# A change to a kernel

A Trainium2 kernel in raw Bass. Each change is traced through the code before it is run; then its result is given, and at the end why.

## The inputs

From the reference program:

~~~python
kernel_name = 'mk_hybrid_d1_jaxref_r8_64ae17'
~~~

The reference program's inputs, by name, type and shape:

~~~text
L0_attn_a_x: float32 [32, 256, 128]
L0_attn_a_W_attn: float32 [384, 128]
L0_attn_a_b_attn: float32 [384]
L0_attn_a_W_proj: float32 [128, 128]
L0_attn_a_b_proj: float32 [128]
L0_attn_b_w_cq: float32 [128, 96]
L0_attn_b_g_qnorm: float32 [96]
L0_attn_b_w_dq_nope: float32 [96, 512]
L0_attn_b_w_dq_rope: float32 [96, 1024]
L0_attn_b_w_ckv: float32 [128, 32]
L0_attn_b_g_kvnorm: float32 [32]
L0_attn_b_w_dk_nope: float32 [32, 512]
L0_attn_b_w_dv: float32 [32, 512]
L0_attn_b_w_krope: float32 [128, 64]
L0_attn_b_w_imp: float32 [128, 1]
L0_attn_b_w_selk: float32 [128, 1536]
L0_attn_b_w_selv: float32 [128, 512]
L0_attn_b_w_wink: float32 [128, 1536]
L0_attn_b_w_winv: float32 [128, 512]
L0_attn_b_w_gate: float32 [128, 3]
L0_attn_b_w_proj: float32 [512, 128]
L0_ffn_w_gate: int32 [384, 128]
L0_ffn_w_up: int32 [384, 128]
L0_ffn_w_down: int32 [128, 384]
~~~

## The kernel

This version passes the check below. Parts that the changes do not touch are left out, as marked.

~~~python
from contextlib import ExitStack
import numpy as np
import concourse.bass as bass
from concourse import mybir
F32 = mybir.dt.float32
BF16 = mybir.dt.bfloat16
I32 = mybir.dt.int32
ALU = mybir.AluOpType
ACT = mybir.ActivationFunctionType
AX_X = mybir.AxisListType.X
NSEQ, T, C = 32, 256, 128
TURNS = NSEQ + 1
P = 128
TB = T // P
H = 16
DA = C // H
HID = 384
HC = HID // P
QL, KVL = 96, 32
NOPE, ROPE, VD = 32, 64, 32
DB = NOPE + ROPE
KEEP = 32
G = 4
NG = H // G
SA, SB = 64, DB
PARTS = 6
KA = PARTS * DA
SMALL = QL + KVL + ROPE + 3
KR, GT = QL + KVL, QL + KVL + ROPE
BIG = -1e30
FFN_SCALE = 1.0 / 127.0
LN_EPS, RMS_EPS = 1e-5, 1e-6
def steps(text):
    return [(w.split(":")[0], int(w.split(":")[1]) if ":" in w else 0) for w in text.split()]
ORDER = steps("""
    A_norm B_t1:0 B_rank B_w:0 B_w:1 A_xT B_w:2 B_w:3 B_t1:1 A_qkv:0 B_wT:0 B_pos B_pv1:0 B_w:4 A_qkv:1
    B_wT:1 B_sel A_split:0 B_w:5 B_wT:2 B_w:6 B_t1:2 B_wT:3 A_split:1 B_w:7 B_wT:4 B_wT:5 B_vw:0 B_pv1:1
    A_turn:0 A_turn:1 B_max3:0 A_turn:2 A_turn:3 B_wT:6 B_wT:7 B_t1:3 B_vw:1 A_turn:4 A_turn:5
    B_max3:1 B_pv1:2 A_turn:6 A_turn:7 B_ks:0 B_max3:2 B_ks:1 A_max:0 B_pv1:3 B_ks:2 B_max3:3 B_ks:3
    A_max:1 B_vs B_m3 A_max:2 B_ksT A_max:3 B_s2:0 A_m B_s2:1
    B_t3:0 A_t:0 B_p2:0 B_pv3:0 A_t:1 A_pv:0 B_p2:1 A_t:2 A_pv:1 B_pv2:0 A_t:3 A_pv:2 B_pv2:1 B_t3:1 A_pv:3
    B_pv2:2 B_pv2:3 B_t3:2 A_yT B_pv3:1 A_out F0_norm B_t3:3 F0_xT B_pv3:2 B_keep F0_h:0 F0_h:1 B_pv3:3
    F0_h:2 B_oT:0 B_oT:1 F0_out B_norm B_out F1_norm B_xT B_small B_imp F1_xT B_gate B_rms F1_h:0 B_nT F1_h:1
    B_q:0 F1_h:2 B_kv:0 B_q:1 B_kv:1 B_krope B_k1r:0 B_k1r:1 F1_out
    B_q:2 B_qT:0 B_kv:2 B_q:3 B_qT:1 B_k1T:0 B_k1T:2 B_kv:3 B_q:4 B_qT:2 B_k1T:1 B_k1T:3 B_q:5 B_qT:3
    B_max1:0 B_q:6 B_k1T:4 B_qT:4 B_k1T:5 B_q:7 B_qT:5 B_max1:1 B_k1T:6 B_k1T:7 B_qT:6 B_max1:2 B_qT:7 B_max1:3 B_m1
""")
_HEADS = dict(A_max=3, B_max1=3, B_max3=3, B_s2=1)
_T = dict(A_t=3, B_t1=3, B_t3=3)
_PV = dict(A_pv=1, B_pv1=1, B_pv2=1, B_pv3=1)
_ACT = "A_xT A_turn A_yT F0_xT B_xT B_small B_imp B_nT B_m1 B_m3 B_kv B_qT B_k1T B_vw B_wT B_sel B_ksT B_p2 B_oT F1_xT"
_DVE = "A_qkv A_m A_out F0_h F0_out B_gate B_q B_w B_pos B_ks B_vs B_out F1_h F1_out"
MISC_BY = {**dict.fromkeys(_ACT.split(), "act"), **dict.fromkeys(_DVE.split(), "dve")}
_NORM = dict(A_norm=1, F0_norm=1, B_norm=1, F1_norm=1)
GIVES = {
# ... lines 56 to 63 left out
    "low_left": {"A_m": 1}, "shift_set": {"A_m": 1},
    "tanh": {"F0_h": 1, "F1_h": 1},
    "roped": dict(B_q=1, B_w=1, B_ks=1), "krope": {"B_krope": 1}, "k1_full": {"B_k1r": 1},
    "z_exp": {"B_gate": 1}, "picked": {"B_rank": 1}, "onehot": {"B_pos": 1},
    "p2": {"B_s2": 1}, "summed": {"B_pv2": 1, "B_pv3": 1},
}
CHAINS = {"dve_step": 68, "pool_step": 6}
def begun(sem, step):
    return sum(GIVES[sem].get(name, 0) for name, _ in ORDER[:ORDER.index(step)])
def done(sem, name, n=0):
    return begun(sem, (name, n)) + GIVES[sem][name]
PER_TURN = {sem: sum(gives.get(name, 0) for name, _ in ORDER) for sem, gives in GIVES.items()} | CHAINS
MISC_STEPS = [step for step in ORDER if step[0] in MISC_BY]
PV_STEPS = [step for step in ORDER if step[0] in ("A_pv", "B_pv1", "B_pv3")]
RING = 4
RING_STEPS = [step for step in ORDER if step[0] in ("B_q", "B_w")]
def ring_of(name, n):
    return RING_STEPS.index((name, n)) % RING
AHEAD = {"misc_act": 1, "misc_dve": 1, "stored": 16}
def build(nc, a, out):
    ctx = ExitStack()
    with ctx:
        def sb(name, shape, dt=F32):
            return ctx.enter_context(nc.sbuf_tensor(name, shape, dt))
        def bank(name):
            return ctx.enter_context(nc.psum_tensor(name, [P, 512], F32))
# ... lines 90 to 93 left out
        before = sb("before", [P, TB, T])
# ... lines 95 to 121 left out
        idle_p = sb("idle_p", [P, 4])
        x0 = sb("x0", [P, TB, C])
        x1 = sb("x1", [P, TB, C])
        x2 = sb("x2", [P, TB, C])
# ... lines 126 to 134 left out
        xn_b = sb("xn_b", [P, TB, C])
        xnT_b = sb("xnT_b", [P, T])
# ... lines 137 to 142 left out
        negs_a = sb("negs_a", [P, TB, P])
        negs_b = sb("negs_b", [P, TB, P])
# ... lines 145 to 156 left out
        small = sb("small", [P, TB, SMALL])
        imp = sb("imp", [P, T])
# ... lines 159 to 163 left out
        onehot = sb("onehot", [P, TB, KEEP])
# ... lines 165 to 167 left out
        gate = sb("gate", [P, 3])
        square_sum = sb("square_sum", [P, 4])
        nrm = sb("nrm", [P, TB, P])
        nT = sb("nT", [P, T])
# ... lines 172 to 177 left out
        qT = sb("qT", [P, H, T])
        k1T = sb("k1T", [P, H, T])
# ... lines 180 to 182 left out
        v1 = sb("v1", [P, TB, H, VD + 1])
# ... lines 184 to 197 left out
        s = {name: ctx.enter_context(nc.semaphore(f"s_{name}"))
             for name in (*PER_TURN, "c_loaded", "w_turned", "w_copied", "set_dve", "set_pool")}
        def at(i, sem, n):
            return s[sem], i * PER_TURN[sem] + n + AHEAD.get(sem, 0)
        def halves(ap):
            return ap.bitcast(BF16)[:, 1::2]
        USES = {
# ... lines 205 to 208 left out
        def misc_of(name, n=0):
            return misc[begun("misc_full", (name, n)) % 2]
        def emptied(name, n=0):
            return f"misc_{MISC_BY[name]}", done(f"misc_{MISC_BY[name]}", name, n)
        def bank_heads(g, t):
            return (range(G * g, G * g + G), P) if t == 0 else (range(G * g + 2 * t - 2, G * g + 2 * t), T)
        def half_of_probs(t_name, g):
            return begun("sk_full", (t_name, g)) // 3 % 2
        TURNED = [
# ... lines 218 to 221 left out
        LOADED = [
# ... lines 223 to 243 left out
        def of_tokens(ap):
            return ap.rearrange("(n p) c -> p n c", p=P)
        block = ctx.enter_context(nc.Block())
        @block.sync
        def _(sp):
# ... lines 249 to 256 left out
            def load(n):
                sp.dma_start(x0[:, :, :], of_tokens(a["L0_attn_a_x"][n, :, :])).then_inc(s["x_loaded"], 16)
            def store(i):
                sp.wait_ge(*at(i, *emptied("F1_out")))
                sp.dma_start(of_tokens(out[i - 1, :, :]), y[:, :, :]).then_inc(s["stored"], 16)
            load(0)
            sp.wait_ge(*at(0, "x_used", 1))
# ... lines 264 to 271 left out
            store(NSEQ)
            sp.wait_ge(*at(TURNS, "stored", 0))
        @block.tensor
        def _(pe):
# ... lines 276 to 287 left out
            with pe.Fori(0, TURNS) as i:
                def fill(name, n=0):
                    m = begun("misc_full", (name, n))
                    if m >= 2:
                        pe.wait_ge(*at(i, *emptied(*MISC_STEPS[m - 2])))
                    else:
                        pe.wait_ge(*at(i, "misc_act", 0))
                        pe.wait_ge(*at(i, "misc_dve", 0))
                    return misc[m % 2]
                def filled(mm):
                    mm.then_inc(s["misc_full"], 1)
                def taken(name, n=0):
                    pe.wait_ge(*at(i, *emptied(name, n)))
                def carry_waits():
                    pe.ldweights(ident_h[:, :], tile_position=(0, 0))
                def turn_tokens(name, src, sem=None, count=0):
                    b = fill(name)
                    if sem:
                        pe.wait_ge(*at(i, sem, count))
                    for tb in range(TB):
                        mm = pe.transpose(b[:, tb * P:(tb + 1) * P], src[:, tb, :], ident[:, :])
                    filled(mm)
# ... lines 310 to 324 left out
                def t_scores(g, use):
                    k = use["kt"]
                    for t in range(3):
                        n = begun("sk_full", (use["t"], g)) + t
                        if n >= 2:
                            pe.wait_ge(*at(i, "probs", n - 1))
                        b = sk[n % 2]
                        hs, w = bank_heads(g, t)
                        kb = int(t == 0)
                        for j, h in enumerate(hs):
                            cols = b[:, j * w:(j + 1) * w]
                            pe.matmul(cols, use["key"][0:k, h, kb * P:(kb + 1) * P], use["q"][0:k, h, T - w:T],
                                      start=(j == 0), stop=False, skip_group_check=True)
                        diagonal = b[:, :].rearrange("p (j w) -> p j w", w=w)[:, :, 0:P]
                        pe.matmul(diagonal, ident_h[:, :], mask_k[:, :].unsqueeze(1).broadcast_to((P, len(hs), P)),
                                  start=False, stop=True, skip_group_check=True).then_inc(s["sk_full"], 1)
                def pv_bank(name, g):
                    n = begun("ob_full", (name, g))
                    if n >= 2:
                        pe.wait_ge(*at(i, "ob_used", n - 1))
                    return ob[n % 2]
# ... lines 346 to 361 left out
                def project_heads(name, n, g, lhsT, w, rows):
                    b = fill(name, n)
                    filled(pe.matmul(b[0:rows, 0:G * DB], lhsT, w[:, G * g:G * g + G, :], start=True, stop=True))
                def turn_heads(name, n, src):
                    for j in range(G):
                        mm = pe.transpose(misc_of(name, n)[0:DB, j * P:(j + 1) * P], src(j), ident[:, :])
                    filled(mm)
                def turn_roped(name, n, source):
                    fill(name, n)
                    pe.wait_ge(*at(i, "roped", done("roped", source, n)))
                    turn_heads(name, n, lambda j: full[:, ring_of(source, n), j, :])
                def hidden(f, c):
                    b = fill(f"F{f}_h", c)
                    if c == 0:
                        taken(f"F{f}_xT")
                    pe.matmul(b[:, 0:T], wgate[:, c * P:(c + 1) * P], xnT[:, :], start=True, stop=True)
                    filled(pe.matmul(b[:, T:2 * T], wup[:, c * P:(c + 1) * P], xnT[:, :], start=True, stop=True))
                def ffn_out(f):
                    b = fill(f"F{f}_out")
                    taken(f"F{f}_h", HC - 1)
                    for tb in range(TB):
                        for c in range(HC):
                            mm = pe.matmul(b[:, tb * P:(tb + 1) * P], hT[:, c, tb * P:(tb + 1) * P],
                                           wdown[:, c * C:(c + 1) * C], start=(c == 0), stop=(c == HC - 1))
                    filled(mm)
                def a_qkv(tb):
                    b = fill("A_qkv", tb)
                    taken("A_xT")
                    filled(pe.matmul(b[:, 0:3 * C], xnT[:, tb * P:(tb + 1) * P], wqkv[:, :], start=True, stop=True))
# ... lines 391 to 400 left out
                def a_max(g):
                    if g == 0:
                        taken("A_turn", 7)
                    max_scores("A_max", g, USES["A"])
                def a_t(g):
                    if g == 0:
                        pe.wait_ge(*at(i, "shift_set", 1))
                    t_scores(g, USES["A"])
                def a_out(_):
                    b = fill("A_out")
                    taken("A_yT")
                    for tb in range(TB):
                        mm = pe.matmul(b[:, tb * P:(tb + 1) * P], yaT[:, tb * P:(tb + 1) * P], wout[:, :],
                                       start=True, stop=True)
                    filled(mm)
                def b_small(_):
                    b = fill("B_small")
                    taken("B_xT")
                    for tb in range(TB):
                        mm = pe.matmul(b[:, tb * SMALL:(tb + 1) * SMALL], xnT_b[:, tb * P:(tb + 1) * P], wsmall[:, :],
                                       start=True, stop=True)
                    filled(mm)
                def b_imp(_):
                    b = fill("B_imp")
                    filled(pe.matmul(b[:, 0:T], wimp_all[:, :], xnT_b[:, :], start=True, stop=True))
                def b_gate(_):
                    b = fill("B_gate")
                    taken("B_small")
                    for tb in range(TB):
                        mm = pe.matmul(b[:, 0:3], mean_of[:, :], small[:, tb, GT:SMALL], start=(tb == 0), stop=(tb == 1))
                    filled(mm)
                def b_q(n):
                    g, tb = n // 2, n % 2
                    if n == 0:
                        taken("B_nT")
                    project_heads("B_q", n, g, nT[0:QL, tb * P:(tb + 1) * P], wq, P)
                def b_kv(n):
                    tb, is_v = n // 2, n % 2
                    b = fill("B_kv", n)
                    filled(pe.matmul(b[:, :], nT[QL:P, tb * P:(tb + 1) * P],
                                     wkv[QL:P, is_v, :, :].rearrange("p h d -> p (h d)"), start=True, stop=True))
                def b_k1T(n):
                    g, tb = n // 2, n % 2
                    fill("B_k1T", n)
                    taken("B_kv", 2 * tb)
                    pe.wait_ge(*at(i, "k1_full", tb + 1))
                    turn_heads("B_k1T", n, lambda j: k1full[:, tb, G * g + j, :])
                def b_w(n):
                    g, tb = n // 2, n % 2
                    project_heads("B_w", n, g, xnT_b[:, tb * P:(tb + 1) * P], wwink, P)
                def b_vw(tb):
                    b = fill("B_vw", tb)
                    filled(pe.matmul(b[:, :], xnT_b[:, tb * P:(tb + 1) * P], wwinv[:, :, :].rearrange("p h d -> p (h d)"),
                                     start=True, stop=True))
                def b_pos(_):
                    b = fill("B_pos")
                    pe.wait_ge(*at(i, "picked", 1))
                    pe.matmul(b[:, 0:1], before_k[:, :], keep[:, 0:1], start=True, stop=True)
                    pe.matmul(b[:, 1:2], ones[:, :], keep[:, 0:1], start=True, stop=False)
                    filled(pe.matmul(b[:, 1:2], before_k[:, :], keep[:, 1:2], start=False, stop=True))
                def b_sel(_):
                    b = fill("B_sel")
                    pe.wait_ge(*at(i, "onehot", 1))
                    for tb in range(TB):
                        mm = pe.matmul(b[:, 0:KEEP], xn_b[:, tb, :], onehot[:, tb, :], start=(tb == 0), stop=(tb == 1))
                    filled(mm)
                def b_ks(g):
                    if g == 0:
                        taken("B_sel")
                    project_heads("B_ks", g, g, xselT[:, :], wselk, KEEP)
                def b_vs(_):
                    b = fill("B_vs")
                    for j in range(G):
                        mm = pe.matmul(b[KEEP * j:KEEP * (j + 1), 0:NG * VD], xselT[:, :], wselv[:, j::G, :],
                                       start=True, stop=True)
                    filled(mm)
                def b_ksT(_):
                    b = fill("B_ksT")
                    pe.wait_ge(*at(i, "roped", done("roped", "B_ks", NG - 1)))
                    carry_waits()
                    for h in range(H):
                        mm = pe.transpose(b[0:DB, h * KEEP:(h + 1) * KEEP], ksfull[:, h, :], ident[0:KEEP, 0:KEEP])
                    filled(mm)
                def b_s2(tb):
                    if tb == 0:
                        taken("B_ksT")
                    n = begun("sq_full", ("B_s2", tb))
                    pe.wait_ge(*at(i, "sq_used", n - 1))
                    for h in range(H):
                        mm = pe.matmul(sq[n % 2][:, h * KEEP:(h + 1) * KEEP], qT[0:DB, h, tb * P:(tb + 1) * P],
                                       ksT[:, h, :], start=True, stop=True)
                    mm.then_inc(s["sq_full"], 1)
                def b_p2(tb):
                    b = fill("B_p2", tb)
                    pe.wait_ge(*at(i, "p2", tb + 1))
                    for g in range(NG):
                        mm = pe.transpose(b[:, g * P:(g + 1) * P],
                                          part[:, 1, tb, G * g:G * g + G, :].rearrange("p h d -> p (h d)"), ident[:, :])
                    filled(mm)
# ... lines 500 to 509 left out
                def b_max3(g):
                    taken("B_wT", 2 * g + 1)
                    max_scores("B_max3", g, USES["3"])
                def b_max1(g):
                    taken("B_qT", 2 * g + 1)
                    taken("B_k1T", 2 * g + 1)
                    max_scores("B_max1", g, USES["1"])
                def b_t3(g):
                    if g == 0:
                        taken("B_m3")
                    t_scores(g, USES["3"])
                def b_t1(g):
                    if g == 0:
                        pe.wait_ge(*at(i, "misc_act", 0))
                    t_scores(g, USES["1"])
                def b_pv3(g):
                    if g == 0:
                        taken("B_vw", 1)
                    pv("B_pv3", g, USES["3"])
                def b_oT(tb):
                    b = fill("B_oT", tb)
                    if tb == 0:
                        pe.wait_ge(*at(i, "summed", PER_TURN["summed"]))
                    for n in range(NG):
                        mm = pe.transpose(b[:, n * P:(n + 1) * P],
                                          part[:, 0, tb, G * n:G * n + G, :].rearrange("p h d -> p (h d)"), ident[:, :])
                    filled(mm)
                def b_out(_):
                    b = fill("B_out")
                    taken("B_oT", 1)
                    for tb in range(TB):
                        for n in range(NG):
                            mm = pe.matmul(b[:, tb * P:(tb + 1) * P], oT[:, n, tb * P:(tb + 1) * P], wproj[:, n, :],
                                           start=(n == 0), stop=(n == NG - 1))
                    filled(mm)
# ... lines 545 to 570 left out
        def _(act):
            for n, (name, integer, dst, k) in enumerate(TURNED):
                act.wait_ge(s["w_turned"], n + 1)
                act.activation(dst[:, :], misc[0][:, 0:k * P], ACT.Copy).then_inc(s["w_copied"], 1)
            act.activation(idle[:, 0:1], ident[:, 0:1], ACT.Copy).then_inc(s["misc_act"], AHEAD["misc_act"])
            with act.Fori(0, TURNS) as i:
                def empty(name, n, dst, src):
                    act.wait_ge(*at(i, "misc_full", done("misc_full", name, n)))
                    act.activation(dst, src(misc_of(name, n)), ACT.Copy).then_inc(s["misc_act"], 1)
                def tokens_out(name, dst):
                    empty(name, 0, dst[:, :], lambda b: b[:, 0:T])
                def heads_out(name, n, dst):
                    g, tb = n // 2, n % 2
                    empty(name, n, dst[0:DB, G * g:G * g + G, tb * P:(tb + 1) * P],
                          lambda b: b[0:DB, :].rearrange("p (j t) -> p j t", t=P))
                def shifts_out(name):
                    empty(name, 0, qT[SB:P, :, :], lambda b: b[SB:P, 0:T].unsqueeze(1).broadcast_to((P - SB, H, T)))
                def values_out(name, n, dst):
                    empty(name, n, dst, lambda b: b[:, :].rearrange("p (h d) -> p h d", h=H))
                def exps(g, use):
                    first = begun("sk_full", (use["t"], g))
                    for t in range(3):
                        act.wait_ge(*at(i, "sk_full", first + t + 1))
                        if t == 0 and first >= 6:
                            act.wait_ge(*at(i, "ob_full", done("ob_full", *PV_STEPS[first // 3 - 2])))
                        act.activation(probs[:, half_of_probs(use["t"], g), t, :], sk[(first + t) % 2][:, :], ACT.Exp,
                                       scale=use["scale"]).then_inc(s["probs"], 1)
                def hidden(f, c):
                    act.wait_ge(*at(i, "misc_full", done("misc_full", f"F{f}_h", c)))
                    act.activation(th[:, c % 2, :], misc_of(f"F{f}_h", c)[:, 0:T], ACT.Tanh, scale=0.5)\
                        .then_inc(s["tanh"], 1)
                def a_turn(n):
                    tb, is_k, half = n // 4, n // 2 % 2, n % 2
                    empty("A_turn", n, (kTa if is_k else qTa)[0:KA, half * 8:half * 8 + 8, tb * P:(tb + 1) * P],
                          lambda b: b[0:KA, :].bitcast(BF16).rearrange("p (j t) -> p j t", t=P))
                def b_keep(_):
                    act.wait_ge(*at(i, "misc_dve", 0))
                    act.activation(x2_old[:, :, :], x2[:, :, :], ACT.Copy).then_inc(s["kept"], 1)
                def b_gate(_):
                    act.wait_ge(*at(i, *emptied("B_gate")))
                    act.activation(zexp[:, :], z[:, :], ACT.Exp).then_inc(s["z_exp"], 1)
                def b_s2(tb):
                    act.wait_ge(*at(i, "sq_used", done("sq_used", "B_s2", tb)))
                    act.activation(part[:, 1, tb, :, :], part[:, 1, tb, :, :], ACT.Exp, scale=DB ** -0.5)\
                        .then_inc(s["p2"], 1)
                def b_kv(n):
                    tb, is_v = n // 2, n % 2
                    values_out("B_kv", n, v1[:, tb, :, 0:VD] if is_v else k1full[:, tb, :, 0:NOPE])
                def four_out(name, tb, dst):
                    empty(name, tb, dst[:, :, tb * P:(tb + 1) * P], lambda b: b[:, :].rearrange("p (n t) -> p n t", t=P))
                part_of = dict(
                    A_xT=lambda _: tokens_out("A_xT", xnT), A_turn=a_turn, A_t=lambda g: exps(g, USES["A"]),
# ... lines 623 to 625 left out
                    B_keep=b_keep, B_xT=lambda _: tokens_out("B_xT", xnT_b),
                    B_small=lambda _: empty("B_small", 0, small[:, :, :].rearrange("p n c -> p (n c)"),
                                            lambda b: b[:, 0:TB * SMALL]),
                    B_imp=lambda _: tokens_out("B_imp", imp), B_gate=b_gate, B_nT=lambda _: tokens_out("B_nT", nT),
                    B_kv=b_kv, B_qT=lambda n: heads_out("B_qT", n, qT), B_k1T=lambda n: heads_out("B_k1T", n, k1T),
                    B_vw=lambda tb: values_out("B_vw", tb, vw[:, tb, :, 0:VD]),
                    B_wT=lambda n: heads_out("B_wT", n, kwT),
# ... lines 633 to 643 left out
        def _(dve):
# ... lines 645 to 664 left out
            dve.memset(mean_of[:, :], 1.0 / T)
            dve.memset(wimp_all[:, :], 1.0).then_inc(s["dve_step"], 1)
            dve.wait_ge(s["dve_step"], 1)
            dve.memset(k1T[0:DB, :, :], 0.0)
            for data in (qT, x2, xn_b, negs_a, negs_b):
                dve.memset(data[:, :, :], 0.0)
            dve.memset(qTa[KA - 16:SA, :, :], 0.0)
            dve.memset(kTa[KA - 16:SA, :, :], 0.0)
            for data in (xnT_b, imp, gate):
                dve.memset(data[:, :], 0.0)
            dve.memset(v1[:, :, :, 0:VD], 0.0)
            dve.memset(spare[:, 0:1], 0.0).then_inc(s["stored"], 2 * AHEAD["stored"])
            dve.memset(spare[:, 2:3], 0.0).then_inc(s["misc_dve"], AHEAD["misc_dve"])
            dve.tensor_scalar(wimp_all[:, :], wimp_all[:, :], wimp[:, 0:1], None, ALU.mult).then_inc(s["set_dve"], 1)
            with dve.Fori(0, TURNS) as i:
                chain = [0]
                def then(ins):
                    chain[0] += 1
                    ins.then_inc(s["dve_step"], 1)
                    dve.wait_ge(s["dve_step"], i * PER_TURN["dve_step"] + chain[0] + 1)
                def full_bank(name, n=0):
                    dve.wait_ge(*at(i, "misc_full", done("misc_full", name, n)))
                    return misc_of(name, n)
                def empties(ins):
                    ins.then_inc(s["misc_dve"], 1)
                def written(name, n=0):
                    dve.wait_ge(*at(i, *emptied(name, n)))
                def norm(name, x, dst):
                    for tb in range(TB):
                        ins = dve.bn_stats(stats[:, tb, :], x[:, tb, :])
                    then(ins)
                    dve.memset(spare[:, 1:2], 0.0)
                    for tb in range(TB):
                        ins = dve.bn_aggr(mv[:, tb, :], stats[:, tb, :])
                    then(ins)
                    dve.tensor_scalar(var[:, 0:TB], mv[:, :, 1], LN_EPS, None, ALU.add).then_inc(s["var"], 1)
                    dve.wait_ge(*at(i, "rstd", done("rstd", name)))
                    for tb in range(TB):
                        ins = dve.tensor_scalar(dst[:, tb, :], x[:, tb, :], mv[:, tb, 0:1], rstd[:, tb:tb + 1],
                                                ALU.subtract, ALU.mult)
                    ins.then_inc(s["xn"], 1)
                def maxima(name, g, dst, first):
                    for t in range(3):
                        n = begun("sq_full", (name, g)) + t
                        dve.wait_ge(*at(i, "sq_full", n + 1))
                        hs, w = bank_heads(g, t)
                        dve.tensor_reduce(dst[:, int(t > 0), first + hs[0]:first + hs[-1] + 1],
                                          sq[n % 2][:, :].rearrange("p (j w) -> p j w", w=w), AX_X, ALU.max,
                                          negate=True).then_inc(s["sq_used"], 1)
# ... lines 714 to 724 left out
                def scale_out(name, g, d, dst, by_gate):
                    n = begun("ob_full", (name, g))
                    dve.wait_ge(*at(i, "ob_full", n + 1))
                    rd = rden[:, n % 2, :, :]
                    o = ob[n % 2][:, 0:TB * G * (d + 1)].rearrange("p (n j d) -> p n j d", n=TB, j=G)
                    then(dve.reciprocal(rd, o[:, :, :, d]))
                    if by_gate is not None:
                        then(dve.tensor_scalar(rd, rd, by_gate, None, ALU.mult))
                    dve.tensor_tensor(dst, o[:, :, :, 0:d], rd.unsqueeze(3).broadcast_to((P, TB, G, d)),
                                      ALU.mult).then_inc(s["ob_used"], 1)
                def branch_out(name, g, a_part):
                    scale_out(name, g, VD, part[:, a_part, :, G * g:G * g + G, :], gate[:, a_part:a_part + 1])
                def rope(name, n, dst, tb, rows):
                    b = full_bank(name, n)
                    v = b[0:rows, 0:G * DB].rearrange("p (j d) -> p j d", j=G)
                    r = begun("roped", (name, n))
                    if r >= 2:
                        dve.wait_ge(*at(i, "roped", r - 1))
                    dve.tensor_tensor(dst, v, cosx[0:rows, tb, :].unsqueeze(1).broadcast_to((rows, G, DB)), ALU.mult)
                    halves_swapped = v[:, :, NOPE:DB].rearrange("p j (e d) -> p j e d", e=2)[:, :, ::-1, :]
                    sines = sinx[0:rows, tb, :].rearrange("p (e d) -> p e d", e=2).unsqueeze(1)
                    empties(dve.tensor_tensor(
                        swapped[0:rows, r % 2, :, :].rearrange("p j (e d) -> p j e d", e=2), halves_swapped,
                        sines.broadcast_to((rows, G, 2, ROPE // 2)), ALU.mult))
                def rope_ring(name, n):
                    before_it = RING_STEPS.index((name, n)) - RING
                    if before_it >= 0:
                        source, m = RING_STEPS[before_it]
                        dve.wait_ge(*at(i, "misc_full", done("misc_full", source + "T", m)))
                    rope(name, n, full[:, ring_of(name, n), :, :], n % 2, P)
                def hidden(f, c):
                    b = full_bank(f"F{f}_h", c)
                    dve.wait_ge(*at(i, "tanh", done("tanh", f"F{f}_h", c)))
                    then(dve.scalar_tensor_tensor(out=hmid[:, c % 2, :], in0=th[:, c % 2, :], scalar=1.0,
                                                  in1=b[:, 0:T], op0=ALU.add, op1=ALU.mult))
                    empties(dve.scalar_tensor_tensor(out=hT[:, c, :], in0=hmid[:, c % 2, :], scalar=0.5,
                                                     in1=b[:, T:2 * T], op0=ALU.mult, op1=ALU.mult))
                def add_out(name, x, dst):
                    b = full_bank(name)
                    empties(dve.tensor_tensor(dst[:, :, :], b[:, 0:T].rearrange("p (n c) -> p n c", c=C), x[:, :, :],
                                              ALU.add))
                    written(name)
                def a_norm(_):
                    dve.wait_ge(*at(i, "x_loaded", 16))
                    norm("A_norm", x0, xn)
                def a_qkv(tb):
                    b = full_bank("A_qkv", tb)
                    dve.tensor_tensor(va[:, tb, :, 0:DA], b[:, 2 * C:3 * C].rearrange("p (h d) -> p h d", h=H),
                                      bqkv[:, 2 * C:3 * C].rearrange("p (h d) -> p h d", h=H), ALU.add)
                    empties(dve.tensor_tensor(qk[:, tb, :], b[:, 0:2 * C], bqkv[:, 0:2 * C], ALU.add))
# ... lines 775 to 784 left out
                def a_out(_):
                    add_out("A_out", x0, x1)
                    dve.tensor_tensor(x1[:, :, :], x1[:, :, :], bout[:, :].unsqueeze(1).broadcast_to((P, TB, C)), ALU.add)\
                        .then_inc(s["x_used"], 1)
                def f0_norm(_):
                    dve.wait_ge(*at(i, "x_used", 1))
                    norm("F0_norm", x1, xn)
                def f0_out(_):
                    dve.wait_ge(*at(i, "kept", 1))
                    add_out("F0_out", x1, x2)
                def f1_out(_):
                    dve.wait_ge(*at(i, "stored", 0))
                    add_out("F1_out", x3, y)
                def b_gate(_):
                    b = full_bank("B_gate")
                    then(dve.tensor_reduce(zmax[:, :], b[:, 0:3], AX_X, ALU.max))
                    empties(dve.tensor_scalar(z[:, :], b[:, 0:3], zmax[:, 0:1], None, ALU.subtract))
                def b_rms(_):
                    dve.wait_ge(*at(i, *emptied("B_small")))
                    for j, (c0, c1) in enumerate(((0, QL), (QL, KR))):
                        for tb in range(TB):
# ... lines 806 to 809 left out
                    dve.tensor_scalar(var[:, 2:4], square_sum[:, 2:4], 1.0 / KVL, RMS_EPS, ALU.mult, ALU.add)\
                        .then_inc(s["var"], 1)
                    dve.wait_ge(*at(i, "rstd", done("rstd", "B_rms")))
                    for tb in range(TB):
                        dve.tensor_scalar(nrm[:, tb, 0:QL], small[:, tb, 0:QL], rstd[:, tb:tb + 1], None, ALU.mult)
                        ins = dve.tensor_scalar(nrm[:, tb, QL:P], small[:, tb, QL:KR], rstd[:, 2 + tb:3 + tb], None,
                                                ALU.mult)
                    ins.then_inc(s["nrm"], 1)
                    dve.wait_ge(*at(i, "z_exp", 1))
                    then(dve.tensor_reduce(zmax[:, :], zexp[:, :], AX_X, ALU.add))
                    then(dve.reciprocal(zmax[:, :], zmax[:, :]))
                    then(dve.tensor_scalar(gate[:, :], zexp[:, :], zmax[:, 0:1], None, ALU.mult))
                def b_krope(_):
                    k = small[:, :, KR:GT]
                    dve.tensor_tensor(kr[:, :, :], k, cosx[:, :, NOPE:DB], ALU.mult)
                    then(dve.tensor_tensor(kr_swapped[:, :, :].rearrange("p n (e d) -> p n e d", e=2),
                                           k.rearrange("p n (e d) -> p n e d", e=2)[:, :, ::-1, :],
                                           sinx[:, :, :].rearrange("p n (e d) -> p n e d", e=2), ALU.mult))
                    dve.tensor_tensor(kr[:, :, :], kr[:, :, :], kr_swapped[:, :, :], ALU.add).then_inc(s["krope"], 1)
                def b_rank(_):
                    dve.wait_ge(*at(i, "misc_act", 0))
                    for tb in range(TB):
                        then(dve.tensor_tensor_reduce(work[:, 0:P], imp[:, tb * P:(tb + 1) * P], ident[:, :], 1.0, 0.0,
                                                      ALU.mult, ALU.add, icol[:, tb:tb + 1]))
                        then(dve.scalar_tensor_tensor(out=work[:, :], in0=imp[:, :], scalar=icol[:, tb:tb + 1],
                                                      in1=before[:, tb, :], op0=ALU.is_equal, op1=ALU.mult))
                        then(dve.scalar_tensor_tensor(out=work[:, :], in0=imp[:, :], scalar=icol[:, tb:tb + 1],
                                                      in1=work[:, :], op0=ALU.is_gt, op1=ALU.add))
                        then(dve.tensor_reduce(rank[:, tb:tb + 1], work[:, :], AX_X, ALU.add))
                    dve.tensor_scalar(keep[:, :], rank[:, :], float(KEEP), None, ALU.is_lt).then_inc(s["picked"], 1)
                def b_pos(_):
                    b = full_bank("B_pos")
                    empties(dve.tensor_copy(pos[:, :], b[:, 0:TB]))
                    written("B_pos")
                    for tb in range(TB):
                        ins = dve.tensor_scalar(onehot[:, tb, :], slots[:, :], pos[:, tb:tb + 1], keep[:, tb:tb + 1],
                                                ALU.is_equal, ALU.mult)
                    ins.then_inc(s["onehot"], 1)
                def b_vs(_):
                    b = full_bank("B_vs")
                    for j in range(G):
                        rows = slice(KEEP * j, KEEP * (j + 1))
                        ins = dve.tensor_copy(vsel[rows, :, j, 0:VD], b[rows, 0:NG * VD].rearrange("p (g d) -> p g d", g=NG))
                    empties(ins)
                def b_s2(tb):
                    n = begun("sq_full", ("B_s2", tb))
                    dve.wait_ge(*at(i, "sq_full", n + 1))
                    b = sq[n % 2][:, :].rearrange("p (h w) -> p h w", w=KEEP)
                    then(dve.tensor_reduce(negm_sel[:, tb, :], b, AX_X, ALU.max, negate=True))
                    dve.tensor_tensor(part[:, 1, tb, :, :], b, negm_sel[:, tb, :].unsqueeze(2).broadcast_to((P, H, KEEP)),
                                      ALU.add).then_inc(s["sq_used"], 1)
                part_of = dict(
                    A_norm=a_norm, A_qkv=a_qkv, A_split=a_split, A_max=lambda g: maxima("A_max", g, negs_a, SA),
                    A_m=a_m,
                    A_pv=lambda g: scale_out("A_pv", g, DA, ya[:, :, G * DA * g:G * DA * (g + 1)]
                                             .rearrange("p n (j d) -> p n j d", j=G), None),
                    A_out=a_out, F0_norm=f0_norm, F0_h=lambda c: hidden(0, c), F0_out=f0_out,
                    B_norm=lambda _: norm("B_norm", x2, xn_b), B_gate=b_gate, B_rms=b_rms, B_krope=b_krope,
                    B_q=lambda n: rope_ring("B_q", n), B_w=lambda n: rope_ring("B_w", n),
                    B_max1=lambda g: maxima("B_max1", g, negs_b, SB),
                    B_rank=b_rank, B_pos=b_pos, B_ks=lambda g: rope("B_ks", g, ksfull[:, G * g:G * g + G, :], 0, KEEP),
# ... lines 871 to 881 left out
        def _(pool):
            pool.memset(idle_p[:, :], 0.0)
            pool.memset(vsel[:, :, :, :], 0.0).then_inc(s["pool_step"], 1)
            pool.memset(minus_half[:, :], -0.5).then_inc(s["set_pool"], 1)
            pool.wait_ge(s["set_pool"], 1)
            with pool.Fori(0, TURNS) as i:
                chain = [0]
                def then(ins):
                    chain[0] += 1
                    ins.then_inc(s["pool_step"], 1)
                    pool.wait_ge(s["pool_step"], i * PER_TURN["pool_step"] + chain[0] + 1)
                def carry_waits():
                    pool.tensor_tensor(idle_p[:, 2:3], idle_p[:, 0:1], idle_p[:, 1:2], ALU.add)
                def rsqrt(name, n):
                    pool.wait_ge(*at(i, "var", done("var", name)))
                    pool.tensor_tensor(rstd[:, 0:n], var[:, 0:n], minus_half[:, 0:n], ALU.pow).then_inc(s["rstd"], 1)
                def a_split(tb):
                    k = qk[:, tb, C:2 * C].rearrange("p (h d) -> p h d", h=H)
                    r = rest_k[:, :].rearrange("p (h d) -> p h d", h=H)
                    pool.wait_ge(*at(i, *emptied("A_qkv", tb)))
                    carry_waits()
                    pool.tensor_copy(kstack[:, tb, :, 3, :], k)
                    pool.tensor_copy(kstack[:, tb, :, 5, :], k)
                    then(pool.tensor_copy(kstack[:, tb, :, 0, :], k))
                    then(pool.tensor_tensor(r, k, kstack[:, tb, :, 0, :], ALU.subtract))
                    carry_waits()
                    pool.tensor_copy(kstack[:, tb, :, 4, :], r)
                    then(pool.tensor_copy(kstack[:, tb, :, 1, :], r))
                    pool.tensor_tensor(kstack[:, tb, :, 2, :], r, kstack[:, tb, :, 1, :], ALU.subtract)\
                        .then_inc(s["k_split"], 1)
                    pool.wait_ge(*at(i, "k_split", tb + 1))
                def b_k1r(tb):
                    if tb == 0:
                        pool.wait_ge(*at(i, "krope", 1))
                        pool.wait_ge(*at(i, "misc_full", done("misc_full", "B_oT", 1)))
                        carry_waits()
                    pool.tensor_copy(k1full[:, tb, :, NOPE:DB], kr[:, tb, :].unsqueeze(1).broadcast_to((P, H, ROPE)))\
                        .then_inc(s["k1_full"], 1)
                def add_swapped(name, n, dst, rows):
                    pool.wait_ge(*at(i, *emptied(name, n)))
                    pool.tensor_tensor(dst, dst, swapped[0:rows, begun("roped", (name, n)) % 2, :, :], ALU.add)\
                        .then_inc(s["roped"], 1)
                def add_branch(name, g, a_part):
                    pool.wait_ge(*at(i, "ob_used", done("ob_used", name, g)))
                    if begun("summed", (name, g)):
                        pool.wait_ge(*at(i, "summed", begun("summed", (name, g))))
                    first, other = (part[:, k, :, G * g:G * g + G, :] for k in (0, a_part))
                    pool.tensor_tensor(first, first, other, ALU.add).then_inc(s["summed"], 1)
                part_of = dict(
                    A_norm=lambda _: rsqrt("A_norm", TB), F0_norm=lambda _: rsqrt("F0_norm", TB),
# ... lines 932 to 942 left out
def constants():
# ... lines 944 to 952 left out
    return {
# ... lines 954 to 958 left out
        "c_slots": np.tile(np.arange(KEEP, dtype=np.float32), (P, 1)),
# ... lines 960 to 962 left out
INPUTS = ["L0_attn_a_x", "L0_attn_a_W_attn", "L0_attn_a_b_attn", "L0_attn_a_W_proj", "L0_attn_a_b_proj",
# ... lines 964 to 967 left out
def kernel(**inputs):
# ... lines 969 to 973 left out
    args = {name: nc.dram_tensor(name, v.shape, mybir.dt.from_np(v.dtype), kind="ExternalInput").ap()
            for name, v in arrays.items()}
    out = nc.dram_tensor("out", (NSEQ, T, C), F32, kind="ExternalOutput").ap()
# ... lines 977 to 980 left out
~~~

## The check

Each version is built for the chip and then run in the instruction-level simulator with its race detector on. The run must end, and the outputs must be finite and agree with the reference within bounds. A version can fail by a data race, a semaphore race, a deadlock, NaN or inf, wrong values, a read of memory that it has not written, or a refusal by the build. The simulator fills memory that was never written with NaN and refuses most reads of bytes that still belong to an earlier tile.

## Change 1, to the kernel above

~~~diff
--- before.py
+++ after.py
@@ -33,17 +33,16 @@
 def steps(text):
     return [(w.split(":")[0], int(w.split(":")[1]) if ":" in w else 0) for w in text.split()]
 ORDER = steps("""
-    A_norm B_t1:0 B_rank B_w:0 B_w:1 A_xT B_w:2 B_w:3 B_t1:1 A_qkv:0 B_wT:0 B_pos B_pv1:0 B_w:4 A_qkv:1
-    B_wT:1 B_sel A_split:0 B_w:5 B_wT:2 B_w:6 B_t1:2 B_wT:3 A_split:1 B_w:7 B_wT:4 B_wT:5 B_vw:0 B_pv1:1
-    A_turn:0 A_turn:1 B_max3:0 A_turn:2 A_turn:3 B_wT:6 B_wT:7 B_t1:3 B_vw:1 A_turn:4 A_turn:5
-    B_max3:1 B_pv1:2 A_turn:6 A_turn:7 B_ks:0 B_max3:2 B_ks:1 A_max:0 B_pv1:3 B_ks:2 B_max3:3 B_ks:3
-    A_max:1 B_vs B_m3 A_max:2 B_ksT A_max:3 B_s2:0 A_m B_s2:1
-    B_t3:0 A_t:0 B_p2:0 B_pv3:0 A_t:1 A_pv:0 B_p2:1 A_t:2 A_pv:1 B_pv2:0 A_t:3 A_pv:2 B_pv2:1 B_t3:1 A_pv:3
-    B_pv2:2 B_pv2:3 B_t3:2 A_yT B_pv3:1 A_out F0_norm B_t3:3 F0_xT B_pv3:2 B_keep F0_h:0 F0_h:1 B_pv3:3
-    F0_h:2 B_oT:0 B_oT:1 F0_out B_norm B_out F1_norm B_xT B_small B_imp F1_xT B_gate B_rms F1_h:0 B_nT F1_h:1
-    B_q:0 F1_h:2 B_kv:0 B_q:1 B_kv:1 B_krope B_k1r:0 B_k1r:1 F1_out
-    B_q:2 B_qT:0 B_kv:2 B_q:3 B_qT:1 B_k1T:0 B_k1T:2 B_kv:3 B_q:4 B_qT:2 B_k1T:1 B_k1T:3 B_q:5 B_qT:3
-    B_max1:0 B_q:6 B_k1T:4 B_qT:4 B_k1T:5 B_q:7 B_qT:5 B_max1:1 B_k1T:6 B_k1T:7 B_qT:6 B_max1:2 B_qT:7 B_max1:3 B_m1
+    B_rank A_norm B_krope B_k1r:0 A_xT B_k1r:1 B_q:0 B_q:1 A_qkv:0 B_kv:0 B_kv:1 A_split:0 B_q:2 B_qT:0 A_qkv:1
+    B_kv:2 B_q:3 A_split:1 B_qT:1 B_k1T:0 A_turn:0 B_kv:3 B_k1T:1 B_gate A_turn:1 B_q:4 B_qT:2 A_turn:2 B_k1T:2
+    B_max1:0 A_turn:3 B_q:5 B_qT:3 A_turn:4 B_k1T:3 B_soft A_turn:5 B_q:6 B_qT:4 B_k1T:4 A_turn:6 B_max1:1 B_q:7
+    A_turn:7 B_qT:5 B_k1T:5 A_max:0 B_pos B_qT:6 A_max:1 B_k1T:6 B_max1:2 A_max:2 B_qT:7 B_k1T:7 B_sel A_max:3
+    B_max1:3 B_w:0 A_m B_w:1 B_m1 A_t:0 B_w:2 B_wT:0 A_t:1 B_w:3 A_pv:0 B_t1:0 B_wT:1 B_wT:2 B_ks:0 A_pv:1 A_t:2
+    B_wT:3 B_pv1:0 B_t1:1 B_ks:1 A_pv:2 A_t:3 B_max3:0 B_ks:2 B_w:4 B_ks:3 B_w:5 B_pv1:1 B_t1:2 B_max3:1 B_wT:4
+    B_vs B_wT:5 B_ksT B_w:6 B_w:7 A_pv:3 A_yT A_out F0_norm F0_xT B_t1:3 F0_h:0 B_max3:2 B_wT:6 F0_h:1 B_wT:7
+    B_s2:0 B_keep B_max3:3 F0_h:2 B_s2:1 B_m3 F0_out B_p2:0 B_p2:1 B_vw:0 B_norm B_vw:1 B_pv1:2 B_t3:0 B_xT
+    B_pv1:3 B_pv2:0 B_t3:1 B_small B_pv2:1 B_imp B_pv3:0 B_t3:2 B_rms B_pv2:2 B_pv3:1 B_t3:3 B_nT B_pv2:3
+    B_pv3:2 B_pv3:3 B_oT:0 B_oT:1 B_out F1_norm F1_xT F1_h:0 F1_h:1 F1_h:2 F1_out
 """)
 _HEADS = dict(A_max=3, B_max1=3, B_max3=3, B_s2=1)
 _T = dict(A_t=3, B_t1=3, B_t3=3)
@@ -64,7 +63,7 @@
     "low_left": {"A_m": 1}, "shift_set": {"A_m": 1},
     "tanh": {"F0_h": 1, "F1_h": 1},
     "roped": dict(B_q=1, B_w=1, B_ks=1), "krope": {"B_krope": 1}, "k1_full": {"B_k1r": 1},
-    "z_exp": {"B_gate": 1}, "picked": {"B_rank": 1}, "onehot": {"B_pos": 1},
+    "z_exp": {"B_soft": 1}, "picked": {"B_rank": 1}, "onehot": {"B_pos": 1},
     "p2": {"B_s2": 1}, "summed": {"B_pv2": 1, "B_pv3": 1},
 }
 CHAINS = {"dve_step": 68, "pool_step": 6}
@@ -79,7 +78,7 @@
 RING_STEPS = [step for step in ORDER if step[0] in ("B_q", "B_w")]
 def ring_of(name, n):
     return RING_STEPS.index((name, n)) % RING
-AHEAD = {"misc_act": 1, "misc_dve": 1, "stored": 16}
+AHEAD = {"misc_act": PER_TURN["misc_act"], "misc_dve": PER_TURN["misc_dve"], "stored": 16}
 def build(nc, a, out):
     ctx = ExitStack()
     with ctx:
@@ -210,6 +209,9 @@
             return misc[begun("misc_full", (name, n)) % 2]
         def emptied(name, n=0):
             return f"misc_{MISC_BY[name]}", done(f"misc_{MISC_BY[name]}", name, n)
+        def emptied_before(name, n=0):
+            sem, count = emptied(name, n)
+            return sem, count - PER_TURN[sem]
         def bank_heads(g, t):
             return (range(G * g, G * g + G), P) if t == 0 else (range(G * g + 2 * t - 2, G * g + 2 * t), T)
         def half_of_probs(t_name, g):
@@ -288,16 +290,14 @@
             with pe.Fori(0, TURNS) as i:
                 def fill(name, n=0):
                     m = begun("misc_full", (name, n))
-                    if m >= 2:
-                        pe.wait_ge(*at(i, *emptied(*MISC_STEPS[m - 2])))
-                    else:
-                        pe.wait_ge(*at(i, "misc_act", 0))
-                        pe.wait_ge(*at(i, "misc_dve", 0))
+                    pe.wait_ge(*at(i, *(emptied if m >= 2 else emptied_before)(*MISC_STEPS[m - 2])))
                     return misc[m % 2]
                 def filled(mm):
                     mm.then_inc(s["misc_full"], 1)
                 def taken(name, n=0):
                     pe.wait_ge(*at(i, *emptied(name, n)))
+                def taken_before(name, n=0):
+                    pe.wait_ge(*at(i, *emptied_before(name, n)))
                 def carry_waits():
                     pe.ldweights(ident_h[:, :], tile_position=(0, 0))
                 def turn_tokens(name, src, sem=None, count=0):
@@ -425,18 +425,20 @@
                     filled(pe.matmul(b[:, 0:T], wimp_all[:, :], xnT_b[:, :], start=True, stop=True))
                 def b_gate(_):
                     b = fill("B_gate")
-                    taken("B_small")
+                    taken_before("B_small")
                     for tb in range(TB):
                         mm = pe.matmul(b[:, 0:3], mean_of[:, :], small[:, tb, GT:SMALL], start=(tb == 0), stop=(tb == 1))
                     filled(mm)
                 def b_q(n):
                     g, tb = n // 2, n % 2
                     if n == 0:
-                        taken("B_nT")
+                        taken_before("B_nT")
                     project_heads("B_q", n, g, nT[0:QL, tb * P:(tb + 1) * P], wq, P)
                 def b_kv(n):
                     tb, is_v = n // 2, n % 2
                     b = fill("B_kv", n)
+                    if n == 0:
+                        taken_before("B_nT")
                     filled(pe.matmul(b[:, :], nT[QL:P, tb * P:(tb + 1) * P],
                                      wkv[QL:P, is_v, :, :].rearrange("p h d -> p (h d)"), start=True, stop=True))
                 def b_k1T(n):
@@ -447,6 +449,8 @@
                     turn_heads("B_k1T", n, lambda j: k1full[:, tb, G * g + j, :])
                 def b_w(n):
                     g, tb = n // 2, n % 2
+                    if n == 0:
+                        taken_before("B_xT")
                     project_heads("B_w", n, g, xnT_b[:, tb * P:(tb + 1) * P], wwink, P)
                 def b_vw(tb):
                     b = fill("B_vw", tb)
@@ -520,7 +524,7 @@
                     t_scores(g, USES["3"])
                 def b_t1(g):
                     if g == 0:
-                        pe.wait_ge(*at(i, "misc_act", 0))
+                        taken("B_m1")
                     t_scores(g, USES["1"])
                 def b_pv3(g):
                     if g == 0:
@@ -596,6 +600,8 @@
                         act.activation(probs[:, half_of_probs(use["t"], g), t, :], sk[(first + t) % 2][:, :], ACT.Exp,
                                        scale=use["scale"]).then_inc(s["probs"], 1)
                 def hidden(f, c):
+                    if c >= 2:
+                        act.wait_ge(*at(i, *emptied(f"F{f}_h", c - 2)))
                     act.wait_ge(*at(i, "misc_full", done("misc_full", f"F{f}_h", c)))
                     act.activation(th[:, c % 2, :], misc_of(f"F{f}_h", c)[:, 0:T], ACT.Tanh, scale=0.5)\
                         .then_inc(s["tanh"], 1)
@@ -604,9 +610,9 @@
                     empty("A_turn", n, (kTa if is_k else qTa)[0:KA, half * 8:half * 8 + 8, tb * P:(tb + 1) * P],
                           lambda b: b[0:KA, :].bitcast(BF16).rearrange("p (j t) -> p j t", t=P))
                 def b_keep(_):
-                    act.wait_ge(*at(i, "misc_dve", 0))
+                    act.wait_ge(*at(i, *emptied_before("F0_out")))
                     act.activation(x2_old[:, :, :], x2[:, :, :], ACT.Copy).then_inc(s["kept"], 1)
-                def b_gate(_):
+                def b_soft(_):
                     act.wait_ge(*at(i, *emptied("B_gate")))
                     act.activation(zexp[:, :], z[:, :], ACT.Exp).then_inc(s["z_exp"], 1)
                 def b_s2(tb):
@@ -626,7 +632,7 @@
                     B_keep=b_keep, B_xT=lambda _: tokens_out("B_xT", xnT_b),
                     B_small=lambda _: empty("B_small", 0, small[:, :, :].rearrange("p n c -> p (n c)"),
                                             lambda b: b[:, 0:TB * SMALL]),
-                    B_imp=lambda _: tokens_out("B_imp", imp), B_gate=b_gate, B_nT=lambda _: tokens_out("B_nT", nT),
+                    B_imp=lambda _: tokens_out("B_imp", imp), B_soft=b_soft, B_nT=lambda _: tokens_out("B_nT", nT),
                     B_kv=b_kv, B_qT=lambda n: heads_out("B_qT", n, qT), B_k1T=lambda n: heads_out("B_k1T", n, k1T),
                     B_vw=lambda tb: values_out("B_vw", tb, vw[:, tb, :, 0:VD]),
                     B_wT=lambda n: heads_out("B_wT", n, kwT),
@@ -665,14 +671,12 @@
             dve.memset(mean_of[:, :], 1.0 / T)
             dve.memset(wimp_all[:, :], 1.0).then_inc(s["dve_step"], 1)
             dve.wait_ge(s["dve_step"], 1)
-            dve.memset(k1T[0:DB, :, :], 0.0)
-            for data in (qT, x2, xn_b, negs_a, negs_b):
+            for data in (small, x2, xn_b, negs_a, negs_b):
                 dve.memset(data[:, :, :], 0.0)
             dve.memset(qTa[KA - 16:SA, :, :], 0.0)
             dve.memset(kTa[KA - 16:SA, :, :], 0.0)
-            for data in (xnT_b, imp, gate):
+            for data in (xnT_b, nT, imp):
                 dve.memset(data[:, :], 0.0)
-            dve.memset(v1[:, :, :, 0:VD], 0.0)
             dve.memset(spare[:, 0:1], 0.0).then_inc(s["stored"], 2 * AHEAD["stored"])
             dve.memset(spare[:, 2:3], 0.0).then_inc(s["misc_dve"], AHEAD["misc_dve"])
             dve.tensor_scalar(wimp_all[:, :], wimp_all[:, :], wimp[:, 0:1], None, ALU.mult).then_inc(s["set_dve"], 1)
@@ -815,11 +819,13 @@
                         ins = dve.tensor_scalar(nrm[:, tb, QL:P], small[:, tb, QL:KR], rstd[:, 2 + tb:3 + tb], None,
                                                 ALU.mult)
                     ins.then_inc(s["nrm"], 1)
+                def b_soft(_):
                     dve.wait_ge(*at(i, "z_exp", 1))
                     then(dve.tensor_reduce(zmax[:, :], zexp[:, :], AX_X, ALU.add))
                     then(dve.reciprocal(zmax[:, :], zmax[:, :]))
                     then(dve.tensor_scalar(gate[:, :], zexp[:, :], zmax[:, 0:1], None, ALU.mult))
                 def b_krope(_):
+                    dve.wait_ge(*at(i, *emptied_before("B_small")))
                     k = small[:, :, KR:GT]
                     dve.tensor_tensor(kr[:, :, :], k, cosx[:, :, NOPE:DB], ALU.mult)
                     then(dve.tensor_tensor(kr_swapped[:, :, :].rearrange("p n (e d) -> p n e d", e=2),
@@ -827,7 +833,7 @@
                                            sinx[:, :, :].rearrange("p n (e d) -> p n e d", e=2), ALU.mult))
                     dve.tensor_tensor(kr[:, :, :], kr[:, :, :], kr_swapped[:, :, :], ALU.add).then_inc(s["krope"], 1)
                 def b_rank(_):
-                    dve.wait_ge(*at(i, "misc_act", 0))
+                    dve.wait_ge(*at(i, *emptied_before("B_imp")))
                     for tb in range(TB):
                         then(dve.tensor_tensor_reduce(work[:, 0:P], imp[:, tb * P:(tb + 1) * P], ident[:, :], 1.0, 0.0,
                                                       ALU.mult, ALU.add, icol[:, tb:tb + 1]))
@@ -864,7 +870,7 @@
                     A_pv=lambda g: scale_out("A_pv", g, DA, ya[:, :, G * DA * g:G * DA * (g + 1)]
                                              .rearrange("p n (j d) -> p n j d", j=G), None),
                     A_out=a_out, F0_norm=f0_norm, F0_h=lambda c: hidden(0, c), F0_out=f0_out,
-                    B_norm=lambda _: norm("B_norm", x2, xn_b), B_gate=b_gate, B_rms=b_rms, B_krope=b_krope,
+                    B_norm=lambda _: norm("B_norm", x2, xn_b), B_gate=b_gate, B_soft=b_soft, B_rms=b_rms, B_krope=b_krope,
                     B_q=lambda n: rope_ring("B_q", n), B_w=lambda n: rope_ring("B_w", n),
                     B_max1=lambda g: maxima("B_max1", g, negs_b, SB),
                     B_rank=b_rank, B_pos=b_pos, B_ks=lambda g: rope("B_ks", g, ksfull[:, G * g:G * g + G, :], 0, KEEP),
@@ -913,7 +919,6 @@
                 def b_k1r(tb):
                     if tb == 0:
                         pool.wait_ge(*at(i, "krope", 1))
-                        pool.wait_ge(*at(i, "misc_full", done("misc_full", "B_oT", 1)))
                         carry_waits()
                     pool.tensor_copy(k1full[:, tb, :, NOPE:DB], kr[:, tb, :].unsqueeze(1).broadcast_to((P, H, ROPE)))\
                         .then_inc(s["k1_full"], 1)
~~~

### Trace

1. Hunks in order.
 - `ORDER`: rewritten. Each turn now runs branch B of the previous sequence up to its keys, and ends with F1.
 - `z_exp`: given by `B_soft`.
 - `AHEAD`: `misc_act` and `misc_dve` start at a whole turn's count.
 - `emptied_before`: new; names last turn's emptying.
 - `fill`: one wait instead of two when m < 2. `taken_before` is new, used in `b_gate`, `b_q`, `b_kv`, `b_w`.
 - `b_t1`: waits for `B_m1` of this turn.
 - ACT `hidden`: extra wait guarding `th`. `b_keep` waits `emptied_before("F0_out")`.
 - ACT `b_gate` becomes `b_soft`.
 - DVE setup: memsets of `k1T[0:DB]`, `qT`, `gate`, `v1` go; `small`, `nT` come.
 - DVE `b_soft` is split from `b_rms`. `b_krope` and `b_rank` get new waits.
 - Pool `b_k1r`: the wait on `B_oT:1` is removed.

2. Semaphore arithmetic. ACT empties per turn: 1+8+1+1+1+1+1+1+1+1+4+8+8+2+8+1+1+2+2+1 = 54. DVE: 2+1+1+3+1+1+8+8+1+4+1+1+3+1 = 36. Together 90, even, so bank parity `begun(...) % 2` holds across turns. `MISC_STEPS[-2]` is `F1_h:2` (count 35) and `[-1]` is `F1_out` (36). At i=0, `emptied_before` asks 0+35-36+36 = 35, then 36; the setup `memset(spare[:, 2:3])` gives 36. At i=1 it asks 71 and 72, exactly last turn's increments. At i=32, 32·36+36 = 1188. Each of these two semaphores is raised by one engine in its own order, so no foreign increment can meet the wait.

3. Does dropping the `misc_act` wait in `fill` let `A_xT` write `misc[0]` while ACT still copies a weight out of it? `A_xT` transposes `xn`, which DVE makes in `A_norm`, after `b_rank` has waited `emptied_before("B_imp")`. At i=0 only the ACT `idle` activation, issued after the copies on a strict FIFO, satisfies that. The `xn` wait argument in `A_xT`'s call is in left-out lines; `taken_before("B_nT")` orders later weight reads as well.

4. `b_k1r` without `B_oT`. Could Pool overwrite `k1full[..., NOPE:DB]` while last turn's `B_k1T` reads it? Pool waits `krope`; DVE `b_krope` waits `emptied_before("B_small")`. In the new order `B_small` follows `B_k1T:7` on PE, whose matmuls complete in program order. ACT emptied `B_small` only after PE filled it, so the reads are over. `kr` itself: `B_k1T` waits `k1_full`, so last turn's Pool read precedes too. Covered.

5. `small`, `nT`, `xnT_b` now carry sequence i-1 into turn i. ACT rewrites `small` after PE fills `B_small`; PE has by then passed `B_gate` and `B_k1T` (waiting `k1_full`, hence `krope`). `nT`: `B_nT` fills after every `B_q` and `B_kv`. `xnT_b`: `B_vw:1` and all `B_w` precede `B_xT`. `xn_b`: DVE `B_norm` follows `B_ks`, whose banks come after `B_sel`. The first turn reads the zero memsets of `small`, `nT`, `xnT_b`, and PE's first `fill` on `misc_dve` follows those memsets.

6. Removed memsets. `qT[0:DB]` is written by `B_qT` and `k1T[0:DB]` by `B_k1T`; each `b_max1(g)` has `taken("B_qT", 2 * g + 1)` and the k1T twin, both earlier in `ORDER` for g=0 through 3. Rows SB=96 upward come from `B_m1`, which `b_t1` awaits. `v1` is filled by `B_kv:1`, `:3` before `B_pv1:0`. `gate` is written in `B_soft`, whose last `then` completes before any branch output. No reader is left without a writer, the unseen `max_scores` rows aside.

7. Rings. For `full`, step k waits for the transpose of k-4: q:4 needs qT:0, q:7 qT:3, w:0 qT:4, w:3 qT:7, w:4 wT:0, w:7 wT:3. All stand earlier in `ORDER`. `roped` is 20 a turn, even, so `swapped` keeps its halves.

8. Probabilities. t order: A0 A1 b1:0 A2 b1:1 A3 b1:2 b1:3 b3:0..3. `PV_STEPS`: A0 A1 p1:0 A2 p1:1 A3 p1:2 p1:3 p3:0..3. The same sequence, so `PV_STEPS[first // 3 - 2]` frees the right half, and each awaited PV precedes its t step (A_pv:3 before B_t1:3; p3:1 before B_t3:3). `pv_bank` with n < 2 has no wait, but `B_oT:0` waits all eight `summed`, after the last `ob_used`. No cycle.

9. Shared `qT[SB:]` rows and `negs_b`: `B_m3` comes after `B_t1:3` on PE; `B_max3:0` after `B_m1`. `b_keep`: last turn's DVE read of `x2_old` in `B_out` precedes `F1_out`, on which this turn's early fills wait, and ACT has emptied those. F0_out waits `kept`.

10. `th`: c=2 rewrites half 0 after `emptied(F_h:0)`; F1's c=0 follows `F0_out`, which took `F0_h:2`. The `rstd` columns: between `B_rms` and `F1_norm` DVE runs `then`-waited operations, so Pool's next write comes after the reads. The chain total stays 68, since `b_soft` carries the three `then`s out of `b_rms`.

11. `B_rank` is now DVE's first step. Its first instruction reads `imp`, memset three instructions earlier by DVE; formerly `A_norm`'s `then` waits lay between. The Trainium skill says DRAIN does not make a same-engine read-after-write safe, though one intervening operation removed the stale read in its measurement. What orders it? `misc_act` comes from ACT, which waited `w_turned` from PE. Whether PE waited the `set_dve` increment raised after the memsets before turning weights is in left-out lines. If so, the chain DVE–PE–ACT–DVE closes it; the printed lines establish neither answer.

12. Deadlock sweep: `B_s2:0` on ACT needs DVE past `F0_h:1`, whose tanh ACT issued earlier; `B_soft` needs `B_gate`; `B_sel` needs `B_pos`. Every awaited step is the same step, one earlier in `ORDER`, or in last turn.

13. Weighing. No certain fault appears; values keep sequence i-1 for B's attention, `B_out` and F1 in turn i, so `out[i - 1]` is unchanged. The riskiest access is the first `imp` read in `b_rank`, with `emptied_before("B_imp")` as its line, resting on unseen setup; if it is not ordered, a data race is met first. The forecast is a pass.

Verdict before the run: it passes the check (chance of passing: 66 in 100).

### Result

The version failed with a data race.

~~~text
RaceCondition: Single-core race (core 0)
READ(imp) without proper synchronization with prior op WRITE(imp) which is DVE instruction #32, but this READ is only synchronized with DVE instructions through #22.
Prior Instruction I-2103 : DVE Memset out=[dt.float32@imp_set:[[256, 128], [1, 256]]] mode=Const constant=0 
Current Instruction I-2117 : DVE TENSOR_TENSOR_REDUCE wait:S[s_misc_act]>=R[DVE_tmp_2114] out=[dt.float32@work_set:[[256, 128], [1, 128]], dt.float32@icol_set:[[2, 128], [1, 1]]] in=[dt.float32@imp_set:[[256, 128], [1, 128]], dt.float32@ident_set:[[128, 128], [1, 128]], 0, 1] isa_opcode=174 verify=True op_name=TENSOR_TENSOR_REDUCE rd1_en=True subdim=0 shape=CustomDveShape.TTSS imm2=0.0 row=1 perf_max=0 stateful=False 
~~~

## Trying a fix

Step 11 found it. Memset I-2103 is DVE #32, the tenth after the `wimp_all` memset, #22, which the `dve_step` wait covers; I-2117 carries only `s_misc_act`. DVE must wait on its own `misc_dve` increment before the loop; there the wait also covers `small` in `b_krope`.

~~~diff
--- before.py
+++ after.py
@@ -680,4 +680,5 @@
             dve.memset(spare[:, 0:1], 0.0).then_inc(s["stored"], 2 * AHEAD["stored"])
             dve.memset(spare[:, 2:3], 0.0).then_inc(s["misc_dve"], AHEAD["misc_dve"])
+            dve.wait_ge(s["misc_dve"], AHEAD["misc_dve"])
             dve.tensor_scalar(wimp_all[:, :], wimp_all[:, :], wimp[:, 0:1], None, ALU.mult).then_inc(s["set_dve"], 1)
             with dve.Fori(0, TURNS) as i:
~~~

The `misc_dve` increment sits on memset #34, after the `imp` memset, so the wait puts all setup memsets before the loop's first read. It asks for exactly 36, which one earlier DVE instruction supplies; no count changes and no cycle arises. What remains is a fault that the stop at turn 0 hid, in the new order's unseen `max_scores`, `B_m1` or `pv` lines. The reuse of buffers across turns traces clean elsewhere, so a pass is more likely. Chance of passing: 80 in 100.

The patched version failed with a data race.

~~~text
RaceCondition: Single-core race (core 0)
WRITE(idle_p) without proper synchronization with prior op WRITE(idle_p) which is Pool instruction #10, but this WRITE is only synchronized with Pool instructions through #9.
Prior Instruction I-3021 :  PL TensorTensor wait:S[s_krope]>=R[Pool_tmp_3018] out=[dt.float32@idle_p_set+2:[[4, 128], [1, 1]]] in=[dt.float32@idle_p_set:[[4, 128], [1, 1]], dt.float32@idle_p_set+1:[[4, 128], [1, 1]]] op=AluOpType.add 
Current Instruction I-3037 :  PL TensorTensor wait:S[s_misc_dve]>=R[Pool_tmp_3034] out=[dt.float32@idle_p_set+2:[[4, 128], [1, 1]]] in=[dt.float32@idle_p_set:[[4, 128], [1, 1]], dt.float32@idle_p_set+1:[[4, 128], [1, 1]]] op=AluOpType.add 
~~~

### A second try, on top of the first

The first fault is gone; it hid another. I-3021, Pool #10, is the `carry_waits()` of `b_k1r(0)`; I-3037 is likely the first one of `a_split(0)`. Both write `idle_p[:, 2:3]`. The change moved `B_k1r:0` close before `A_split:0`, and the latter's `misc_dve` wait shows Pool complete only through #9, the `A_norm` `rsqrt`: DVE waited `rstd` before `A_qkv:0`, and nothing there waits `k1_full`. Within `a_split`, `then` and the final `k_split` wait order the writes; `b_k1r` has no such wait. A repair can order the two or part their bytes. `idle_p` has four columns and the printed loop never writes column 3, so `b_k1r` can write there. A `k1_full` wait would put a wait straight before `b_k1r(1)`'s `tensor_copy`, which the printed Pool code avoids.

~~~diff
--- before.py
+++ after.py
@@ -921,5 +921,5 @@
                     if tb == 0:
                         pool.wait_ge(*at(i, "krope", 1))
-                        carry_waits()
+                        pool.tensor_tensor(idle_p[:, 3:4], idle_p[:, 0:1], idle_p[:, 1:2], ALU.add)
                     pool.tensor_copy(k1full[:, tb, :, NOPE:DB], kr[:, tb, :].unsqueeze(1).broadcast_to((P, H, ROPE)))\
                         .then_inc(s["k1_full"], 1)
~~~

Column 3 is written once a turn. Next turn's write follows `krope`, which reaches back through `B_small` and PE's `k1_full` wait to this turn's Pool copies, so it is ordered. Column 2 returns to the `a_split` writes, ordered by `then` and `k_split`. The inputs are only read, and the setup memset is covered by `set_pool`. Instruction and semaphore counts stay. The run stopped early in turn 0, so a later race, or one in left-out lines, may still show. Chance of passing: 77 in 100.

The patched version passed the check.

The run confirms both repairs together under the checker; no chip ran them. The first wait orders the setup writes and gives up some freedom before the loop. Column 3 parts the bytes and gives up no order. "DVE must wait on its own `misc_dve` increment" is too strong: a wait before the loop on any DVE increment after the `imp` memset would serve. The first try placed what might remain in unseen lines, but the second fault lay in printed ones. The second try is wrong that a `k1_full` wait would have to stand straight before `b_k1r(1)`'s `tensor_copy`: it could stand before the first `carry_waits()` of `a_split(0)`. The move to column 3 only quiets the check: no printed line reads column 2 or column 3, so no printed result depends on the order of those writes.

## Why change 1 failed

The first rule is the checker's and matches the Trainium skill's: program order on DVE does not secure a same-engine read-after-write. Before the change, `A_norm` ran first, and its `then` waits on DVE's own later instructions covered the `imp` memset.

On a chip, two `spare` memsets and a `tensor_scalar` intervene; the skill measured one intervening DVE op to remove the stale read, so likely only the checker objects (not run, and not a guarantee).

The runs showed a second fault. Under the checker, two Pool writes of the same bytes also need the first one's completion to reach the second through a wait or an explicit drain, even for a dummy result such as `idle_p[:, 2:3]`, which no printed line reads. Before the change, `B_k1r:1` was far ahead of the next turn's `A_split:0`, with PE's `k1_full` waits in `b_k1T` between them. Those waits reached Pool's next `carry_waits()` through PE's later fills and DVE's emptying of `A_qkv`. The new `ORDER` puts `A_split:0` ahead of `B_k1T:0`, so its wait on `A_qkv:0` carries nothing of the `B_k1r` steps of the same turn.

The trace in hindsight. Step 11 reached the first pair, yet step 13 forecast a pass by resting on a possible DVE–PE–ACT–DVE chain, "If so, the chain DVE–PE–ACT–DVE closes it", which no printed line supplied. The first message rules it out: the `misc_act` wait brings nothing past #22.

The printed setup ran from the memsets to `Fori` with no DVE wait on `stored`, `misc_dve` or `set_dve`. The step itself noted that `A_norm`'s `then` waits used to stand between. That lost protection, with no printed replacement, should have decided for a race.

Step 11 also miscounted. Three DVE instructions lie between, so the `imp` memset is the fourth before the read, not "three instructions earlier". Step 13 called the wait on `B_imp` the line for that access, but in turn 0 it orders ACT against DVE and not DVE's own memset.

Step 4 followed `k1full` and `kr` through the moved `b_k1r` but not the scratch column that its `carry_waits()` shares with `a_split`; no step did. The patched version gives it another column. Step 1 says that a turn runs branch B of the previous sequence "up to its keys"; the new `ORDER` carries that sequence on through its attention, `B_out` and F1. The counts of 54 and 36 in step 2 recount correctly.

To carry over. When a reordering puts a new step first on VectorE after setup, check that a wait covers VectorE's own setup writes that this step reads; a wait met by another engine's initial credit does not by itself. When it moves two steps of one engine so that the waits that ordered them no longer lie between, check the scratch bytes that both write as well.
